# Prep stage of the graph kernel: edge counts shared between VectorE and ScalarE, and part of the position placement moved to GpSimd

A Trainium2 kernel in raw Bass, reviewed for correctness before it was run.

## The reference

~~~python
import numpy as np
import jax
import jax.numpy as jnp
def _softmax(x, axis=-1):
    return jax.nn.softmax(x, axis=axis)
def _gelu(x):
    return jax.nn.gelu(x, approximate=True)
def _silu(x):
    return jax.nn.silu(x)
def _sigmoid(x):
    return jax.nn.sigmoid(x)
def _layernorm(x, axis=-1, eps=1e-05):
    m = jnp.mean(x, axis=axis, keepdims=True)
    v = jnp.var(x, axis=axis, keepdims=True)
    return (x - m) / jnp.sqrt(v + eps)
def _scatter_add(tgt, idx, src, axis=0):
    return tgt.at[idx].add(src)
def _segment_sum(src, seg, n):
    return jax.ops.segment_sum(src, seg, n)
kernel_name = 'mk_gnn_resnorm_d2_gnn_r32_97d25c'
def setup_inputs(seed: int=0):
    np.random.seed(seed)
    _w = jnp.asarray
    def _rec_inputs():
        import jax
        import jax.numpy as jnp
        _gk = jax.random.key(seed)
        x = -0.0002117 + 1 * jax.random.normal(jax.random.fold_in(_gk, 1), (3125, 256), jnp.float32)
        src = jax.random.randint(jax.random.fold_in(_gk, 2), (50000,), 0, 3125, jnp.int32)
        dst = jax.random.randint(jax.random.fold_in(_gk, 3), (50000,), 0, 3125, jnp.int32)
        _o = jnp.argsort(dst, stable=True)
        src = src[_o]
        dst = dst[_o]
        edge_weight = jax.random.uniform(jax.random.fold_in(_gk, 13), (50000,), jnp.float32, 0.0, 1)
        return (x, src, dst, edge_weight)
    x, src, dst, edge_weight = _rec_inputs()
    def _L0_gnn_setup():
        import jax, jax.numpy as jnp
        import numpy as np
        N = 3125
        E = 100000
        F_IN = 256
        F_OUT = 256
        key = jax.random.key(seed)
        k1, k2, k3, k4, k5 = jax.random.split(key, 5)
        x = jax.random.normal(k1, (N, F_IN), dtype=jnp.float32)
        edge_row = jax.random.randint(k2, (E,), 0, N, dtype=jnp.int32)
        edge_col = jax.random.randint(k3, (E,), 0, N, dtype=jnp.int32)
        edge_val = jax.random.uniform(k4, (E,), dtype=jnp.float32)
        W = jax.random.normal(k5, (2 * F_IN, F_OUT), dtype=jnp.float32) * (1.0 / np.sqrt(2 * F_IN))
        b = jnp.zeros((F_OUT,), dtype=jnp.float32)
        return {'x': x, 'edge_row': edge_row, 'edge_col': edge_col, 'edge_val': edge_val, 'W': W, 'b': b}
    _L0_gnn_all = _L0_gnn_setup()
    _L0_gnn_in = {k: v for k, v in _L0_gnn_all.items() if k in ('W', 'b')}
    del _L0_gnn_all
    def _L1_gnn_setup():
        import jax, jax.numpy as jnp
        import numpy as np
        N = 50000
        D = 256
        H = 8
        C = D // H
        E = 12500
        NEG_SLOPE = 0.2
        def _gatv2_layer(x, src, dst, Wl, Wr, att, b):
            n = x.shape[0]
            xl = (x @ Wl).reshape(n, H, C)
            xr = (x @ Wr).reshape(n, H, C)
            e = jax.nn.leaky_relu(xl[src] + xr[dst], NEG_SLOPE)
            score = jnp.einsum('ehc,hc->eh', e, att)
            smax = jax.ops.segment_max(score, dst, num_segments=n)
            ex = jnp.exp(score - smax[dst])
            denom = jax.ops.segment_sum(ex, dst, num_segments=n)
            alpha = ex / jnp.maximum(denom[dst], 1e-16)
            out = jax.ops.segment_sum(alpha[:, :, None] * xl[src], dst, num_segments=n)
            return out.reshape(n, H * C) + b
        key = jax.random.key(seed)
        ks = jax.random.split(key, 12)
        inp = {'edge_index': jax.random.randint(ks[0], (2, E), 0, N, dtype=jnp.int64) if jax.config.jax_enable_x64 else jax.random.randint(ks[0], (2, E), 0, N), 'node_embedding': jax.random.normal(ks[1], (N, D), jnp.float32) * 0.1}
        for i in range(2):
            inp[f'Wl{i}'] = jax.random.normal(ks[2 + 4 * i], (D, D), jnp.float32) / np.sqrt(D).astype(np.float32)
            inp[f'Wr{i}'] = jax.random.normal(ks[3 + 4 * i], (D, D), jnp.float32) / np.sqrt(D).astype(np.float32)
            inp[f'att{i}'] = jax.random.normal(ks[4 + 4 * i], (H, C), jnp.float32) / np.sqrt(C).astype(np.float32)
            inp[f'b{i}'] = jnp.zeros((D,), jnp.float32)
        return inp
    _L1_gnn_all = _L1_gnn_setup()
    _L1_gnn_in = {k: v for k, v in _L1_gnn_all.items() if k in ('Wl0', 'Wr0', 'att0', 'b0', 'Wl1', 'Wr1', 'att1', 'b1')}
    del _L1_gnn_all
    return {'x': x, 'src': src, 'dst': dst, 'edge_weight': edge_weight, 'L0_gnn_W': _L0_gnn_in['W'], 'L0_gnn_b': _L0_gnn_in['b'], 'L1_gnn_Wl0': _L1_gnn_in['Wl0'], 'L1_gnn_Wr0': _L1_gnn_in['Wr0'], 'L1_gnn_att0': _L1_gnn_in['att0'], 'L1_gnn_b0': _L1_gnn_in['b0'], 'L1_gnn_Wl1': _L1_gnn_in['Wl1'], 'L1_gnn_Wr1': _L1_gnn_in['Wr1'], 'L1_gnn_att1': _L1_gnn_in['att1'], 'L1_gnn_b1': _L1_gnn_in['b1']}
def reference(x, src, dst, edge_weight, L0_gnn_W, L0_gnn_b, L1_gnn_Wl0, L1_gnn_Wr0, L1_gnn_att0, L1_gnn_b0, L1_gnn_Wl1, L1_gnn_Wr1, L1_gnn_att1, L1_gnn_b1):
    import jax
    import jax.numpy as jnp
    def _L0_gnn_ref(x, edge_row, edge_col, edge_val, W, b):
        import jax, jax.numpy as jnp
        import numpy as np
        N = 3125
        E = 100000
        F_IN = 256
        F_OUT = 256
        gathered = edge_val[:, None] * x[edge_col]
        support = jax.ops.segment_sum(gathered, edge_row, num_segments=N)
        h = jnp.concatenate([x, support], axis=1)
        out = h @ W + b
        return jax.nn.relu(out)
    def _L1_gnn_ref(edge_index, node_embedding, Wl0, Wr0, att0, b0, Wl1, Wr1, att1, b1):
        import jax, jax.numpy as jnp
        import numpy as np
        N = 50000
        D = 256
        H = 8
        C = D // H
        E = 12500
        NEG_SLOPE = 0.2
        def _gatv2_layer(x, src, dst, Wl, Wr, att, b):
            n = x.shape[0]
            xl = (x @ Wl).reshape(n, H, C)
            xr = (x @ Wr).reshape(n, H, C)
            e = jax.nn.leaky_relu(xl[src] + xr[dst], NEG_SLOPE)
            score = jnp.einsum('ehc,hc->eh', e, att)
            smax = jax.ops.segment_max(score, dst, num_segments=n)
            ex = jnp.exp(score - smax[dst])
            denom = jax.ops.segment_sum(ex, dst, num_segments=n)
            alpha = ex / jnp.maximum(denom[dst], 1e-16)
            out = jax.ops.segment_sum(alpha[:, :, None] * xl[src], dst, num_segments=n)
            return out.reshape(n, H * C) + b
        n = node_embedding.shape[0]
        loops = jnp.arange(n, dtype=edge_index.dtype)
        src = jnp.concatenate([edge_index[0], loops])
        dst = jnp.concatenate([edge_index[1], loops])
        x = node_embedding
        for Wl, Wr, att, b in ((Wl0, Wr0, att0, b0), (Wl1, Wr1, att1, b1)):
            tmp = _gatv2_layer(x, src, dst, Wl, Wr, att, b)
            x = x + jax.nn.gelu(tmp, approximate=False)
        return x
    edge_index = jnp.stack([src, dst])
    x = _layernorm(x + _L0_gnn_ref(x, src, dst, edge_weight, L0_gnn_W, L0_gnn_b), axis=-1)
    x = _layernorm(x + _L1_gnn_ref(edge_index, x, L1_gnn_Wl0, L1_gnn_Wr0, L1_gnn_att0, L1_gnn_b0, L1_gnn_Wl1, L1_gnn_Wr1, L1_gnn_att1, L1_gnn_b1), axis=-1)
    return x
_drawn_inputs = setup_inputs
def setup_inputs(seed=0):
    import zlib
    import numpy as np
    out = dict(_drawn_inputs(seed))
    spreads = {'L0_gnn_b': (0.0, 0.1), 'L1_gnn_b0': (0.0, 0.1), 'L1_gnn_b1': (0.0, 0.304)}
    factors = {}
    for name, (base, spread) in spreads.items():
        noise = np.random.default_rng([zlib.crc32(name.encode()), seed]).standard_normal(out[name].shape)
        drawn = base * np.exp(spread * noise) if base else spread * noise
        out[name] = jnp.asarray(drawn.astype(out[name].dtype))
    for name, factor in factors.items():
        out[name] = (out[name] * factor).astype(out[name].dtype)
    return out
~~~

## The kernel before

This version passed the check below.

Parts that the change does not touch are left out, as marked.

~~~python
import concourse.bass as bass
from concourse import mybir
from contextlib import ExitStack
FP32 = mybir.dt.float32
BF16 = mybir.dt.bfloat16
I32 = mybir.dt.int32
ALU = mybir.AluOpType
ACT = mybir.ActivationFunctionType
AX = mybir.AxisListType.X
P = 128
N, D, H, E = 3125, 256, 8, 50000
C = D // H
NT = -(-N // P)
NP = NT * P
TAIL = N - (NT - 1) * P
NB = -(-E // P)
EB = NB + 1
EP = EB * P
G = 4
PAIRS = (NB + 2 * NT - 1) // 2
NI = -(-2 * PAIRS // G) * G
NG = NI // G
IR = NI // G
K = P // H
WG = K // G
NW = -(-NI // K)
RING = 3 * WG
LAG = 2 * WG - 2
LINE = H * (K + 1) + P
NJ = NT - 1
VS = EB // G + NJ
XW = D + H
RW = D + 2 * H
UW = D + 1
PW3 = 3 * D // 2
BIG = 1.0e30
NO_EDGE_DST = float(NP + 800)
NOWHERE = 5000.0
SKIP = 60000.0
PIECES = 5
SLOPE = 0.2
EPS = 1e-5
LAST_EDGES = E - (P - 1) * EB
class Chain:
    def __init__(self, eng, sem, base=0):
        self.eng, self.sem, self.n = eng, sem, base
    def __call__(self, ins):
# ... lines 48 to 50 left out
def build(nc, x, src, dst, edge_weight, W0, b0, gat, out):
    top = ExitStack()
    def sb(name, shape, dt):
        return top.enter_context(nc.sbuf_tensor(name, shape, dt))
    def dram(name, shape, dt):
        return nc.dram_tensor(name, shape, dt)
# ... lines 57 to 66 left out
    def stage():
# ... lines 68 to 75 left out
        def sem(name):
            sems.append(nc.alloc_semaphore(name=f"s{k}_{name}"))
            return sems[-1]
        ps = lambda name, shape: ctx.enter_context(nc.psum_tensor(f"p{k}_{name}", shape, FP32))
        return ctx, sem, ps
    with top:
# ... lines 82 to 101 left out
        X = sb("X", [P, NT * D], FP32)
        Xv = X[:, :].rearrange("p (t d) -> p t d", d=D)
        gath = sb("gath", [P, RING * G * RW], FP32)
        ROWS = gath[:, :].rearrange("p (i w) -> p i w", w=RW)
        node = sb("node", [P, NT * (RW + PW3)], FP32)
        ACC = node[:, 0:NT * RW].rearrange("p (t w) -> p t w", t=NT)
        PARTS3 = node[:, NT * RW:].bitcast(BF16).rearrange("p (t c w) -> p t c w", t=NT, c=3)
        XL = node[:, NT * (RW + PW3 - D):].rearrange("p (t w) -> p t w", t=NT)
        SUP = node[:, 0:NT * D].rearrange("p (t d) -> p t d", t=NT)
        WGT = node[:, NT * RW:NT * RW + NI]
        POSI = node[:, NT * RW + NI:NT * RW + 2 * NI].bitcast(I32)
        NLOC = sb("NLOC", [P, NI], FP32)
        END = sb("END", [P, NI], FP32)
        SRCI = sb("SRCI", [P, NI], I32)
        JROW = sb("JROW", [1, P], I32)
        JP = sb("JP", [1, NI // 2], I32)
        FIRST = sb("FIRST", [P, P], FP32)
        RST = sb("RST", [P, NW, P + 1], FP32)
        OWN = sb("OWN", [P, NT, H], FP32)
        LBC = sb("LBC", [P, 4, G * P], BF16)
        HOTS = sb("HOTS", [P, 2, G * P], FP32)
        OHT = HOTS
        EDGE_HOTS = HOTS[:, :, :].rearrange("p s n -> p (s n)").bitcast(BF16).rearrange("p (s n) -> p s n", s=4)
        OH = sb("OH", [P, 2, G, P], FP32)
        work = sb("work", [P, 2 * G * D + 2 * G * (D + H)], FP32)
        T = work[:, 2 * G * D:].rearrange("p (s w) -> p s w", s=2)
        WB = sb("WB", [P, 4 * D], FP32)
        VEC = sb("VEC", [P, 3, D], FP32)
        STATS = sb("STATS", [P, NT, 8], FP32)
        MOM = sb("MOM", [P, NT, 2], FP32)
        RSTD = sb("RSTD", [P, NT, 2], FP32)
        x1_d = dram("x1", [NP, D], FP32)
        X1 = gath[:, 0:NT * D].rearrange("p (t d) -> p t d", d=D)
        WA = sb("WA", [P, 2 * H], FP32)[:, :].rearrange("p (k h) -> p k h", k=2)
        W0S = work[:, 4 * D:8 * D]
        TURNED = node[:, 9984:9984 + NT * D].rearrange("p (t d) -> p t d", d=D)
        ctx, sem, ps = stage()
        with ctx:
            M = node[:, 0:NT * EB]
            CUM = gath[:, 0:NT * EB]
# ... lines 142 to 144 left out
            WL = tmp_w[:, 2 * EB:3 * EB]
            SF = tmp_w[:, 3 * EB:4 * EB]
            DF = tmp_w[:, 4 * EB:5 * EB]
            PV = tmp_w[:, 5 * EB:6 * EB]
            BK = tmp_w[:, 6 * EB:7 * EB]
            POS = tmp_w[:, 7 * EB:8 * EB]
            JUNK = tmp_w[:, 8 * EB:9 * EB]
            NX = tmp_w[:, 9 * EB:10 * EB]
            RESET = tmp_w[:, 0:NI]
            small = ctx.enter_context(nc.sbuf_tensor("prep_small", [P, 640], FP32))
            before, down, up = RST[:, 0, 0:P], RST[:, 1, 0:P], RST[:, 2, 0:P]
            RT = small[:, 8:8 + NT]
            CD = small[:, 40:40 + NT + NJ]
            OFF = small[:, 96:96 + NT]
            BI = small[:, 128:128 + NJ].bitcast(I32)
            BI2 = small[:, 160:160 + NJ].bitcast(I32)
            FB = small[:, 192:192 + NJ]
            SLOTS = small[:, 224:224 + NJ]
            HALFI = small[:, 256:256 + NJ].bitcast(I32)
            HALF2 = small[:, 288:288 + NJ].bitcast(I32)
            S2 = small[:, 320:320 + NJ]
            OFS = small[:, 352:352 + NJ]
            DOF = small[:, 384:384 + NJ]
            VB = small[:, 416:416 + NJ]
            VBI = small[:, 448:448 + NJ].bitcast(I32)
            VBJ = small[:, 480:480 + NJ].bitcast(I32)
            JC = small[:, 512:512 + G + 1]
            JI = small[:, 520:520 + G + 1].bitcast(I32)
            BIX = small[:, 528:528 + G].bitcast(I32)
            BF = small[:, 536:536 + G]
            J128 = small[:, 544:544 + G]
            LE = small[:, 552:552 + G]
            PAST = JUNK[:, 0:G * NJ].rearrange("p (g j) -> p g j", g=G)
# ... lines 178 to 181 left out
            XTP = HOTS[:, :, :].rearrange("p s n -> p (s n)")[:, 0:2 * D].rearrange("p (s d) -> p s d", s=2)
            PS, PD, PP, PW, PV2, PN, VAL, ST, RS, LC, EN = rows[:11]
            LB16 = ctx.enter_context(nc.sbuf_tensor("loc16", [P, G, P], BF16))
            TI = FIRST[:, :].bitcast(I32)
            psum_off = ps("off", [P, 512])
            psum_bnd = ps("bnd", [P, 512])
            psum_edge = ps("edge", [P, 512])
            psum_pos = ps("pos", [P, 512])
            psum_tr = [ps(f"tr{k}", [P, 512]) for k in range(4)]
            pad_set, x_loaded, dst_in, src_in, w_in = sem("pad_set"), sem("x_loaded"), sem("dst_in"), sem("src_in"), sem("w_in")
            consts, chain = sem("consts"), sem("chain")
            dst_ready, edge_ready, edges_ready, edges_stored, zeros_stored = (
                sem("dst_ready"), sem("edge_ready"), sem("edges_ready"), sem("edges_stored"), sem("zeros_stored"))
            counts_ready, bounds_ready, ranks_ready, offsets_ready, placed, pos_summed, pos_ready, pos_stored = (
                sem("counts_ready"), sem("bounds_ready"), sem("ranks_ready"), sem("offsets_ready"), sem("placed"), sem("pos_summed"),
                sem("pos_ready"), sem("pos_stored"))
            steps_ready, steps_stored, steps_back = sem("steps_ready"), sem("steps_stored"), sem("steps_back")
            visits_ready, visits_stored, visits_back = sem("visits_ready"), sem("visits_stored"), sem("visits_back")
            first_in, rows_in, rows_ready, pos_in, skips_ready = sem("first_in"), sem("rows_in"), sem("rows_ready"), sem("pos_in"), sem("skips_ready")
            w0_in, x_turned, x_flat, x_prod, x_kept = sem("w0_in"), sem("x_turned"), sem("x_flat"), sem("x_prod"), sem("x_kept")
            loc_stored, trans, evac, evac_act = sem("loc_stored"), sem("trans"), sem("evac"), sem("evac_act")
            MANY = 112
            PART_B = 22
            def load_edges(eng, tile, flat, done):
                eng.dma_start(tile[0:MANY, :], flat[0:MANY * EB].rearrange("(p c) -> p c", c=EB)).then_inc(done, 16)
                eng.dma_start(tile[MANY:P - 1, :], flat[MANY * EB:(P - 1) * EB].rearrange("(p c) -> p c", c=EB)).then_inc(done, 16)
                eng.dma_start(tile[P - 1:P, 0:LAST_EDGES], flat[(P - 1) * EB:E].rearrange("(a c) -> a c", a=1)).then_inc(done, 16)
            with nc.Block() as block:
                @block.sync
                def _(sp):
# ... lines 212 to 217 left out
                    sp.wait_ge(edges_ready, 1)
                    for arr, flat in ((DF, dst_d), (PV, prev_d), (NX, next_d), (SF, src_d)):
                        sp.dma_start(whole(flat), arr).then_inc(edges_stored, 16)
                    sp.wait_ge(w_in, 48)
# ... lines 222 to 226 left out
                    sp.dma_start(step_d[0, 0:NI].rearrange("(g p) -> p g", p=IR), JI[0:IR, 0:G],
                                 allow_slow_non_contiguous=True).then_inc(steps_stored, 16)
                    sp.wait_ge(steps_stored, 16)
                    sp.dma_start(JP[0:1, :], step_d[:, 0:NI].rearrange("a (c two) -> a c two", two=2)[:, :, 0],
                                 allow_slow_non_contiguous=True).then_inc(steps_back, 16)
                    sp.wait_ge(pos_ready, 1)
                    sp.dma_start(whole(pos_d), POS).then_inc(pos_stored, 16)
# ... lines 234 to 236 left out
                    sp.dma_start(step_d[0, NI:].rearrange("(p a) -> p a", a=1), JI[:, G:G + 1],
                                 allow_slow_non_contiguous=True).then_inc(visits_stored, 16)
                    sp.wait_ge(visits_stored, 16)
                    sp.dma_start(JROW[0:1, :], step_d[:, NI:]).then_inc(visits_back, 16)
# ... lines 241 to 248 left out
                def _(pool):
                    IMP = dict(allow_small_or_imprecise_dtypes=True)
# ... lines 251 to 253 left out
                    pool.memset(up, 0.0).then_inc(consts, 1)
                    pool.memset(ones[:, :], 1.0).then_inc(consts, 1)
                    pool.iota(tile_no[:, :], pattern=[[1, NT]], base=0, channel_multiplier=0, **IMP).then_inc(consts, 1)
                    pool.iota(iota_row[:, :], pattern=[[1, P]], base=0, channel_multiplier=0, **IMP).then_inc(consts, 1)
                    pool.iota(iota_p[:, :], pattern=[[0, 1]], base=0, channel_multiplier=1, **IMP).then_inc(consts, 1)
                    pool.iota(step_no[:, :], pattern=[[IR, G]], base=0, channel_multiplier=1, **IMP).then_inc(consts, 1)
                    pool.wait_ge(consts, 9)
                    pool.affine_select(out=down, in_=down, compare_op=ALU.not_equal, fill=1.0, base=1,
                                       pattern=[[-1, P]], channel_multiplier=1).then_inc(consts, 1)
                    pool.affine_select(out=up, in_=up, compare_op=ALU.not_equal, fill=1.0, base=-1,
                                       pattern=[[-1, P]], channel_multiplier=1).then_inc(consts, 1)
                    pool.affine_select(out=ident[:, :], in_=ident[:, :], compare_op=ALU.not_equal, fill=1.0, base=0,
                                       pattern=[[-1, P]], channel_multiplier=1).then_inc(consts, 1)
                    pool.affine_select(out=before, in_=before, compare_op=ALU.is_ge, fill=1.0, base=0,
                                       pattern=[[-1, P]], channel_multiplier=1).then_inc(consts, 1)
                    pool.wait_ge(edges_stored, 5 * 16)
                    pool.wait_ge(steps_ready, 2)
                    pool.nop(nofuse=True)
                    for row, flat in ((PD, dst_d), (PV2, prev_d), (PN, next_d), (PS, src_d), (PW, w_d)):
                        for g in range(G):
                            pool.indirect_dma_start(row[:, g, :], None, flat[:, :],
                                                    bass.IndirectOffsetOnAxis(BIX[0:IR, g:g + 1], 0)).then_inc(rows_in, 16)
                    pool.wait_ge(pos_stored, 16)
                    pool.nop(nofuse=True)
                    for g in range(G):
                        pool.indirect_dma_start(PP[:, g, :], None, pos_d[:, :],
                                                bass.IndirectOffsetOnAxis(BIX[0:IR, g:g + 1], 0)).then_inc(pos_in, 16)
                @block.vector
                def _(dve):
                    link = Chain(dve, chain)
                    dve.memset(DIi, int(NO_EDGE_DST)).then_inc(pad_set, 1)
                    dve.memset(SIi, NP).then_inc(pad_set, 1)
                    dve.memset(WL, 0.0).then_inc(pad_set, 1)
                    dve.memset(X[:, (NT - 1) * D:], 0.0).then_inc(pad_set, 1)
                    dve.memset(gath[:, 0:UW], 0.0).then_inc(pad_set, 1)
                    link(dve.memset(CD, 0.0))
                    dve.wait_ge(dst_in, 48)
                    dve.tensor_copy(DF, DIi).then_inc(dst_ready, 1)
                    dve.wait_ge(dst_ready, 1)
                    for j in range(NJ):
                        link(dve.tensor_scalar(JUNK, DF, float(P * (j + 1)), 0.0, ALU.is_lt, ALU.add,
                                               accum_out=CD[:, NT + j:NT + j + 1]))
                    dve.tensor_copy(JUNK[:, 0:1], DF[:, 0:1]).then_inc(counts_ready, 1)
                    dve.tensor_copy(PV[:, 1:EB], DF[:, 0:EB - 1])
                    dve.tensor_copy(NX[:, 0:EB - 1], DF[:, 1:EB])
                    dve.wait_ge(src_in, 48)
                    dve.tensor_copy(SF, SIi)
# ... lines 301 to 303 left out
                    dve.memset(PV[0:1, 0:1], -1.0).then_inc(edges_ready, 1)
                    link(dve.tensor_scalar(DIi, SIi, 7, None, ALU.arith_shift_right))
                    link(dve.tensor_copy(BK, DIi))
                    dve.wait_ge(consts, 13)
                    dve.tensor_scalar(minus_p[:, :], iota_p[:, :], -1.0, None, ALU.mult)
                    dve.wait_ge(bounds_ready, 1)
                    link(dve.tensor_copy(BI, psum_bnd[:, NJ:2 * NJ]))
                    link(dve.tensor_scalar(BI2, BI, 7, None, ALU.arith_shift_right))
                    link(dve.tensor_copy(FB, BI2))
                    link(dve.tensor_scalar(SLOTS, FB, 2.0, None, ALU.add))
                    link(dve.tensor_tensor(SLOTS[:, 1:NJ], SLOTS[:, 1:NJ], FB[:, 0:NJ - 1], ALU.subtract))
                    link(dve.tensor_copy(HALFI, SLOTS))
                    link(dve.tensor_scalar(HALF2, HALFI, 1, None, ALU.arith_shift_right))
                    link(dve.tensor_copy(SLOTS, HALF2))
                    link(dve.tensor_tensor_scan(S2, ones[:, 0:NJ], SLOTS, 0.0, ALU.mult, ALU.add))
                    link(dve.tensor_scalar(S2, S2, 2.0, None, ALU.mult))
                    link(dve.tensor_tensor(OFS, FB, S2, ALU.subtract))
                    link(dve.tensor_copy(DOF[:, 0:1], OFS[:, 0:1]))
                    link(dve.tensor_tensor(DOF[:, 1:NJ], OFS[:, 1:NJ], OFS[:, 0:NJ - 1], ALU.subtract))
                    for g in range(G):
                        link(dve.tensor_scalar(PAST[:, g, :], S2, step_no[:, g:g + 1], 0.0,
                                               ALU.is_le, ALU.add, accum_out=JC[:, g:g + 1]))
                    link(dve.tensor_tensor(PAST, PAST, DOF.unsqueeze(1).broadcast_to([P, G, NJ]), ALU.mult))
                    link(dve.tensor_reduce(LE, PAST, AX, ALU.add))
                    link(dve.tensor_tensor(BF, step_no[:, :], LE, ALU.add))
                    dve.tensor_scalar(BF, BF, float(EB - 1), None, ALU.min).then_inc(steps_ready, 1)
                    dve.wait_ge(steps_ready, 1)
                    dve.tensor_copy(BIX, BF).then_inc(steps_ready, 1)
                    dve.tensor_copy(JI[:, 0:G], JC[:, 0:G]).then_inc(steps_ready, 1)
                    dve.tensor_scalar(J128, JC[:, 0:G], float(P), None, ALU.mult)
                    Mv = M.rearrange("p (k c) -> p k c", c=EB)
                    dve.tensor_copy(psum_edge[:, 100:101], ones[:, 0:1])
                    link(dve.tensor_copy(psum_edge[:, 64:64 + NT], tile_no[:, :]))
                    link(dve.tensor_tensor(Mv, BK.unsqueeze(1).broadcast_to([P, NT, EB]),
                                           psum_edge[:, 64:64 + NT].unsqueeze(2).broadcast_to([P, NT, EB]), ALU.is_equal))
                    dve.wait_ge(zeros_stored, 2 * 16)
                    link(dve.tensor_tensor_scan(CUM, psum_edge[:, 100:101].broadcast_to([P, NT * EB]), M, 0.0, ALU.mult, ALU.add))
                    CUMv = CUM.rearrange("p (k c) -> p k c", c=EB)
                    ends = CUMv[:, :, EB - 1]
                    link(dve.tensor_copy(CD[:, 1:NT], ends[:, 0:NT - 1]))
                    dve.tensor_tensor(RT, ends, CD[:, 0:NT], ALU.subtract).then_inc(ranks_ready, 1)
                    dve.wait_ge(offsets_ready, 1)
                    link(dve.scalar_tensor_tensor(OFF, psum_off[:, 0:NT], -1.0, CD[:, 0:NT], ALU.add, ALU.subtract))
                    for k in range(NT):
                        dve.scalar_tensor_tensor(CUMv[:, k, :], CUMv[:, k, :], OFF[:, k:k + 1], Mv[:, k, :], ALU.add, ALU.mult).then_inc(placed, 1)
                    dve.wait_ge(rows_in, 20 * 16)
                    for g in range(G):
                        ins = dve.tensor_scalar(LC[:, g, :], PD[:, g, :], J128[0:IR, g:g + 1], None, ALU.subtract)
                    link(ins)
                    link(dve.tensor_scalar(VAL, LC, 0.0, None, ALU.is_ge))
                    link(dve.scalar_tensor_tensor(VAL, LC, float(P), VAL, ALU.is_lt, ALU.mult))
                    dve.wait_ge(pos_summed, 1)
                    dve.tensor_copy(POS, psum_pos[:, 0:EB]).then_inc(pos_ready, 1)
# ... lines 357 to 361 left out
                    dve.scalar_tensor_tensor(PV2, LC, NOWHERE, VAL, ALU.add, ALU.mult)
                    link(dve.scalar_tensor_tensor(PS, PS, -float(NP), VAL, ALU.add, ALU.mult))
                    dve.tensor_scalar(PS, PS, float(NP), None, ALU.add)
                    link(dve.tensor_scalar(PV2, PV2, -1.0, NOWHERE, ALU.mult, ALU.add))
                    dve.tensor_copy(LB16[0:IR, :, :], LC).then_inc(rows_ready, 1)
                    link(dve.tensor_copy(VBI, psum_bnd[:, 0:NJ]))
                    link(dve.tensor_scalar(VBJ, VBI, 9, None, ALU.arith_shift_right))
                    link(dve.tensor_copy(VB, VBJ))
                    link(dve.tensor_tensor(VB, VB, tile_no[:, 1:NT], ALU.add))
                    link(dve.tensor_scalar(JUNK[:, 0:NJ], VB, iota_p[:, 0:1], 0.0,
                                           ALU.is_le, ALU.add, accum_out=JC[:, G:G + 1]))
                    dve.tensor_copy(JI[:, G:G + 1], JC[:, G:G + 1]).then_inc(visits_ready, 1)
                    dve.wait_ge(pos_in, 4 * 16)
# ... lines 375 to 379 left out
                    link(dve.tensor_copy(T[:, 0, 0:P], TI))
                    dve.tensor_scalar(FIRST[:, :], T[:, 0, 0:P], float(P), None, ALU.mult)
                    dve.wait_ge(trans, 6)
                    dve.tensor_copy(POSI, psum_tr[1][:, 0:NI]).then_inc(evac, 1)
                @block.scalar
                def _(act):
                    act.wait_ge(pad_set, 2)
                    load_edges(act, SIi, src, src_in)
                    act.dma_start(W0B.rearrange("p (k n) -> p k n", k=2), W0[2 * P:4 * P, :].rearrange("(k p) n -> p k n", p=P)).then_inc(w0_in, 16)
                    act.wait_ge(pad_set, 4)
                    act.dma_start(Xv[:, 0:NT - 1, :], x[0:(NT - 1) * P, :].rearrange("(t p) d -> p t d", p=P)).then_inc(x_loaded, 16)
                    act.dma_start(Xv[0:TAIL, NT - 1, :], x[(NT - 1) * P:N, :]).then_inc(x_loaded, 16)
                    def flat(t):
                        act.wait_ge(x_turned, t + 1)
                        if t >= 2:
                            act.wait_ge(x_prod, t - 1)
                        act.activation(XTP[:, t % 2, :], psum_tr[t % 2][:, 0:D], ACT.Copy).then_inc(x_flat, 1)
                    flat(0)
                    for t in range(NT):
# ... lines 399 to 407 left out
                def _(pe):
# ... lines 409 to 424 left out
                            ins.then_inc(x_prod, 1)
                    pe.wait_ge(consts, 11)
                    pe.wait_ge(dst_ready, 1)
                    pe.matmul(psum_edge[:, 0:1], down, DF[:, EB - 1:EB], start=True, stop=True)
                    pe.matmul(psum_edge[:, 1:2], up, DF[:, 0:1], start=True, stop=True).then_inc(edge_ready, 1)
                    pe.wait_ge(counts_ready, 1)
                    pe.matmul(psum_bnd[:, NJ:2 * NJ], ones[:, :], CD[:, NT:NT + NJ], start=True, stop=True).then_inc(bounds_ready, 1)
                    pe.wait_ge(consts, 12)
                    pe.wait_ge(x_loaded, 32)
                    pe.wait_ge(w0_in, 16)
                    turn(0)
                    by_weights(0, PART_B)
                    pe.wait_ge(consts, 13)
                    pe.wait_ge(ranks_ready, 1)
                    pe.matmul(psum_off[:, 0:NT], before, RT, start=True, stop=False)
                    pe.matmul(psum_off[:, 0:NT], ones[:, :], CD[:, 0:NT], start=False, stop=True)
                    pe.matmul(psum_bnd[:, 0:NJ], ones[:, :], CD[:, 1:1 + NJ], start=True, stop=True).then_inc(offsets_ready, 1)
                    CUMv = CUM.rearrange("p (k c) -> p k c", c=EB)
                    for k in range(NT):
                        pe.wait_ge(placed, k + 1)
                        ins = pe.matmul(psum_pos[:, 0:EB], ident[:, :], CUMv[:, k, :], start=(k == 0), stop=(k == NT - 1))
                    ins.then_inc(pos_summed, 1)
                    by_weights(PART_B, NT)
                    pe.wait_ge(x_kept, NT)
                    pe.wait_ge(rows_ready, 1)
                    for k, row in enumerate((PV2, PS, PW, RS, EN, PP)):
# ... lines 451 to 459 left out
        with ctx:
            U = gath[:, 0:4 * G * UW].rearrange("p (s g w) -> p s g w", s=4, g=G)
# ... lines 462 to 465 left out
            RESET = work[:, 0:NI]
            LOWC = work[:, NI:NI + NW]
            LINES = work[0:NW, 512:512 + LINE]
            NEAR = work[0:NW, 496:497]
            NO_EDGE = T[0:1, 1, 0:XW]
            RX = gath[:, 4 * G * UW:4 * G * UW + NW * P]
            FULL = NI // K
            BANKS = -(-NW // 4)
# ... lines 474 to 483 left out
            SPARE = ctx.enter_context(nc.sbuf_tensor("spare", [P, NG], FP32))
            scattered = [sem(f"scattered{k}") for k in range(4)]
            AT = 4 * G * UW + NT * D
            BY_NODE = gath[:, AT:AT + G * P].bitcast(BF16).rearrange("p (s n) -> p s n", s=2)
            BY_EDGE = gath[:, AT + G * P:AT + 2 * G * P].bitcast(BF16).rearrange("p (s n) -> p s n", s=2)
            APART = work[:, 2 * G * D:2 * G * D + G * P]
# ... lines 490 to 492 left out
            with nc.Block() as block:
# ... lines 494 to 524 left out
                def _(dve):
# ... lines 526 to 545 left out
                    def own_weights():
                        WT = OH[:, 1].rearrange("p (k d) q -> p k (d q)", k=2)
# ... lines 548 to 552 left out
                        dve.tensor_reduce(WA, WT.rearrange("p k (h c) -> p k h c", c=C), AX, ALU.add)
                    def scale(q):
                        dve.wait_ge(exp_ready, q + 1)
                        for g in (2, 3):
# ... lines 557 to 633 left out
                def _(act):
                    for q in range(NG):
# ... lines 636 to 662 left out
                        if q >= 2:
                            act.wait_ge(edge_kept[q % 2], 16 * (q // 2))
                        act.activation(BY_EDGE[:, q % 2, :], APART, ACT.Relu, bias=ones[:, 0:1], scale=-1.0).then_inc(edge_hot, 1)
                @block.gpsimd
                def _(pool):
# ... lines 668 to 679 left out
        with ctx:
            U = gath[:, 0:4 * G * UW].rearrange("p (s g w) -> p s g w", s=4, g=G)
            LS = ctx.enter_context(nc.sbuf_tensor("src_local", [P, 2, G], FP32))
# ... lines 683 to 738 left out
        XT = gath[:, 8 * D:12 * D].rearrange("p (s w) -> p s w", s=2)
        REST = OH[:, :, :, :].rearrange("p s g n -> p (s g n)").rearrange("p (s d) -> p s d", s=4)
# ... lines 741 to 754 left out
        with ctx:
            psum_x, psum_o, psum_l = [[ps(f"{n}{k}", [P, 512]) for k in range(2)] for n in "xol"]
            BORDER = (0, 4, 8, 12, 16, 20, 25)
            PARTS = len(BORDER) - 1
            LEAD = BORDER[2]
            DEEP = 6
# ... lines 761 to 764 left out
            LR = gath[:, 0:2 * DEEP * XW].rearrange("p (s k w) -> p s k w", s=DEEP, k=2)
            XTX = gath[:, 2 * DEEP * XW:2 * DEEP * XW + 2 * D].rearrange("p (s w) -> p s w", s=2)
            FREE = 4 * G * UW + NT * D
            ZR = gath[:, FREE:FREE + DEEP * XW].rearrange("p (s h c) -> p s h c", s=DEEP, h=H)
# ... lines 769 to 779 left out
            with nc.Block() as block:
# ... lines 781 to 794 left out
                def _(pool):
                    CLEAR = {18: slice(0, 9), 20: slice(9, 17), 22: slice(17, NT)}
# ... lines 797 to 907 left out
        for layer, (_, _, _, bias) in enumerate(gat):
            ctx, sem, ps = stage()
            with ctx:
# ... lines 911 to 914 left out
                BY_ROW = FINAL = turned[:, 0:P]
                rows = turned[:, P:]
                EXPS = factors[:, 0:P].rearrange("p (k h) -> p k h", h=H)
                KX = H * (K + 1)
                LASTS, FIRSTS = rows[0:1, 0:KX], rows[0:1, KX:2 * KX]
                CARRIED, FACTOR, HANDED = rows[:, 2 * KX:2 * KX + 2], rows[:, 2 * KX + 2:2 * KX + 2 + H], rows[:, 2 * KX:2 * KX + 2 + H]
                def own_buf(name, shape):
                    return ctx.enter_context(nc.sbuf_tensor(f"{name}{layer}", shape, FP32))
                SC = own_buf("scores", [P, 2, H, K])
                FWD = own_buf("forward", [P, P + 1])
                BWD = own_buf("backward", [P, P + 1])
                SHIFTED = own_buf("shifted", [P, K, H])
                CR = own_buf("carries", [P, 2 + H])
                GROW = own_buf("grow", [P, H])
                LN = own_buf("lines", [1, 2, LINE])
                line = own_buf("line", [1, 2 * (KX + 6) + 2 * P + H])
                NEXT = KX + 4
                RUNS, BACKS = line[0:1, 0:KX], line[0:1, NEXT:NEXT + KX]
                BOTH = line[0:1, 0:2 * (NEXT + 2)].rearrange("p (b w) -> p b w", b=2)[:, :, 0:KX].rearrange("p b (h k) -> p b h k", h=H)[:, :, :, 0:K]
                ENDS = line[0:1, 2 * NEXT + 4:2 * NEXT + 4 + 2 * P]
                DROP = line[0:1, 2 * NEXT + 4 + 2 * P:2 * NEXT + 4 + 2 * P + H]
# ... lines 936 to 955 left out
                STEPS = NG + LAG // 2 + 1
                END_OF_ROWS = NG - 2 * WG
# ... lines 958 to 970 left out
                def weigh(eng, q, g0, g1, by):
                    R = slots(q, g0, g1)[:, :, 0:D].rearrange("p g (h c) -> p g h c", h=H)
                    return eng.tensor_tensor(R, R, by.unsqueeze(3).broadcast_to([P, g1 - g0, H, C]), ALU.mult)
                with nc.Block() as block:
                    @block.sync
                    def _(sp):
# ... lines 977 to 984 left out
                        def ahead(sp):
                            sp.dma_start(VEC[:, 0, :], bias.rearrange("(a n) -> a n", a=1).broadcast_to([P, D])).then_inc(next_in, 16)
                            if layer < len(gat) - 1:
                                Wl, Wr, att = gat[layer + 1][0:3]
# ... lines 989 to 1007 left out
                        sp.dma_start(XL, tab_d[0:NP, 0:D].rearrange("(t p) d -> p t d", p=P)).then_inc(rows_back, 16)
                        sp.wait_ge(next_in, 64 if layer < len(gat) - 1 else 16)
                        sp.wait_ge(rows_back, 16)
                    @block.gpsimd
# ... lines 1012 to 1026 left out
                    def _(pe):
# ... lines 1028 to 1043 left out
                        for t in range(STEPS):
# ... lines 1045 to 1069 left out
                            if u is not None:
                                pe.wait_ge(copied, u + 1)
                                pe.transpose(CARRIED[:, 0:1], ENDS[:, 0:P], ident[0:1, 0:1])
                                pe.transpose(CARRIED[:, 1:2], ENDS[:, P:2 * P], ident[0:1, 0:1])
                                pe.matmul(FACTOR, LN[0:1, u % 2, KX:KX + P], DROP, start=True, stop=True).then_inc(grow_ready, 1)
                            u = chunk_at(t, 0)
                            if u is not None:
# ... lines 1077 to 1081 left out
                    def _(dve):
# ... lines 1083 to 1088 left out
                        def product(q):
                            if q == WG * (NW - 1):
                                dve.memset(SC[:, (NW - 1) % 2, :, G * groups(NW - 1):], -BIG)
                            SLOPES = VEC[:, 2, :].rearrange("p (h c) -> p h c", h=H)
                            LAST = Tv[:, q % 2, G - 1, :, 0:C]
# ... lines 1094 to 1113 left out
                        def carry(u):
                            LOWS = LN[0:1, u % 2, 0:KX]
# ... lines 1116 to 1131 left out
                        def shift(u):
                            n = G * groups(u)
                            TOP = FINAL.rearrange("p (h k) -> p k h", h=H)[:, 0:n, :]
# ... lines 1135 to 1146 left out
                        def grow(u, tile):
                            R = ACC[:, bass.ds(tile, 1), 0:D].rearrange("p a (h c) -> p (a h) c", h=H)
                            S = ACC[:, bass.ds(tile, 1), D:XW].rearrange("p a h -> p (a h)")
# ... lines 1150 to 1153 left out
                        def next_weights():
                            WT = LBC[:, :, :].rearrange("p s n -> p (s n)").bitcast(FP32)[:, 0:2 * D].rearrange("p (k d) -> p k d", k=2)
# ... lines 1156 to 1163 left out
                        for t in range(STEPS):
# ... lines 1165 to 1179 left out
                            for a in batch:
                                if a:
                                    add_sum(a - 1, 0, tiles)
                                last = a // WG == NW - 1
                                dve.wait_ge(exps, 2 * (a // WG) + (2 if last else 1))
                                weigh(dve, a, 2, G, slots(a, 2, G)[:, :, D:XW] if last else EXPS[:, G * (a % WG) + 2:G * (a % WG) + G, :]).then_inc(by_dve, 1)
                                if u is not None and a == batch[0]:
                                    carry(u)
# ... lines 1188 to 1203 left out
                    def _(act):
# ... lines 1205 to 1215 left out
                        def weigh_own(a):
                            act.wait_ge(exps, 2 * (a // WG) + 2)
                            for g in range(2):
                                R = slots(a, g, g + 1)[:, 0, :]
# ... lines 1220 to 1225 left out
                        def exponent(u):
                            n = G * groups(u)
                            act.wait_ge(shifted, 2 * u + 2)
                            if u < NW - 1:
                                act.activation(EXPS[:, 0:n, :], SHIFTED[:, 0:n, :], ACT.Exp).then_inc(exps, 1)
                            act.activation(at_chunk(u, n)[:, :, D:XW], SHIFTED[:, 0:n, :], ACT.Exp).then_inc(exps, 1 if u < NW - 1 else 2)
                        def rise(u):
                            act.wait_ge(handed, u + 1)
# ... lines 1234 to 1236 left out
                        def factor(u):
                            act.wait_ge(risen, u + 1)
                            act.activation(GROW[:, :], CR[:, 2:2 + H], ACT.Exp, scale=-1.0).then_inc(grown, 1)
                        act.wait_ge(set_up, 1)
                        relu(0)
# ... lines 1242 to 1260 left out
            with ctx:
                SW = work[:, 0:NT * H].rearrange("p (t h) -> p t h", h=H)
                DN, SHARE, EDGE = [work[:, k * NT * H:(k + 1) * NT * H].rearrange("p (t h) -> p t h", h=H) for k in (1, 2, 3)]
                kept = ps("kept", [P, 512])
                KEEP = kept[:, 0:NT * H].rearrange("p (t h) -> p t h", h=H)
                consts = ps("consts", [P, 512])
                BIAS, SLANT = consts[:, 0:D], consts[:, D:2 * D]
                top_ready, exps_ready, chain, shares_ready, own_ready, gelu_in, gelu_ready = (
                    sem("top_ready"), sem("exps_ready"), sem("chain"), sem("shares_ready"), sem("own_ready"), sem("gelu_in"), sem("gelu_ready"))
                BORDER = (0, 2, 6, 12, 18, 25) if layer < len(gat) - 1 else (0, 4, 10, 14, 20, 25)
# ... lines 1271 to 1292 left out
                def kept_part(dve, link, k):
                    A = ACC[:, span(k), 0:D]
                    link(dve.tensor_tensor(split(A), split(A), by_head(KEEP[:, span(k)]), ALU.mult))
                def merge(dve, link, k):
                    Y = XL[:, span(k)]
# ... lines 1298 to 1300 left out
                def own_parts(pool):
                    pool.wait_ge(shares_ready, 1)
                    for k in range(PIECES):
                        Y = XL[:, span(k)]
# ... lines 1305 to 1312 left out
                if layer < len(gat) - 1:
# ... lines 1314 to 1321 left out
                    DEEP = 6
                    GELUS = (0, 2, 7, 13)
# ... lines 1324 to 1326 left out
                    LR = part(0, 2 * DEEP * XW).rearrange("p (s k w) -> p s k w", s=DEEP, k=2)
                    ZR = part(2 * DEEP * XW, DEEP * XW).rearrange("p (s h c) -> p s h c", s=DEEP, h=H)
# ... lines 1329 to 1448 left out
                else:
# ... lines 1450 to 1453 left out
                    DEEP = 12
                    def joint(t):
                        return sums_x[t // 2 % 6][:, t % 2 * D:(t % 2 + 1) * D]
                    with nc.Block() as block:
# ... lines 1458 to 1471 left out
                        def _(act):
                            def root(k):
                                act.wait_ge(moments, k + 1)
                                act.activation(RSTD[:, span(k), 0], MOM[:, span(k), 1], ACT.Sqrt).then_inc(rooted, 1)
                            def scale(k):
                                act.wait_ge(turned_over, k + 1)
                                for t in range(BORDER[k], BORDER[k + 1]):
                                    act.activation(Xv[:, t, :], joint(t), ACT.Identity, bias=MOM[:, t, 1:2], scale=RSTD[:, t, 1:2]).then_inc(normed, 1)
                            exponents(act)
                            gelu(act, 0)
# ... lines 1482 to 1493 left out
                        def _(pe):
                            for t in range(NT):
# ... lines 1496 to 1502 left out
                                pe.wait_ge(gelu_ready, k + 1)
                                pe.matmul(joint(t), ident[:, :], XL[:, t, :], start=False, stop=True).then_inc(joined, 1)
                        @block.vector
                        def _(dve):
# ... lines 1507 to 1531 left out
_INS = ['x', 'src', 'dst', 'edge_weight', 'L0_gnn_W', 'L0_gnn_b', 'L1_gnn_Wl0', 'L1_gnn_Wr0', 'L1_gnn_att0', 'L1_gnn_b0',
        'L1_gnn_Wl1', 'L1_gnn_Wr1', 'L1_gnn_att1', 'L1_gnn_b1']
def kernel(**inputs):
# ... lines 1535 to 1539 left out
    for name in _INS:
        a = np.ascontiguousarray(inputs[name])
        arrays[f"in_{name}"] = a
        ins.append(nc.dram_tensor(f"in_{name}", a.shape, mybir.dt.from_np(a.dtype), kind="ExternalInput").ap())
    out = nc.dram_tensor("out_0", (N, D), FP32, kind="ExternalOutput").ap()
# ... lines 1545 to 1549 left out
~~~

## The change

The change shortens VectorE's critical path in the prep stage. ScalarE takes the upper 12 of the 24 threshold counts over `DF`, as a `Sign` activation against odd half-step thresholds with an accumulator output, and VectorE turns the signed sums back into counts when it reads `psum_bnd`. GpSimd places the last six of the 25 node tiles of `CUM` by an add and a multiply, while VectorE keeps the first 19. New semaphores join the shares before the matmuls that consume them.

~~~diff
--- before.py
+++ after.py
@@ -197,11 +197,17 @@
                 sem("pos_ready"), sem("pos_stored"))
             steps_ready, steps_stored, steps_back = sem("steps_ready"), sem("steps_stored"), sem("steps_back")
             visits_ready, visits_stored, visits_back = sem("visits_ready"), sem("visits_stored"), sem("visits_back")
             first_in, rows_in, rows_ready, pos_in, skips_ready = sem("first_in"), sem("rows_in"), sem("rows_ready"), sem("pos_in"), sem("skips_ready")
+            odd_set, cd_clear, act_counts, offs_ready, moved, placed_late = (
+                sem("odd_set"), sem("cd_clear"), sem("act_counts"), sem("offs_ready"), sem("moved"), sem("placed_late"))
             w0_in, x_turned, x_flat, x_prod, x_kept = sem("w0_in"), sem("x_turned"), sem("x_flat"), sem("x_prod"), sem("x_kept")
             loc_stored, trans, evac, evac_act = sem("loc_stored"), sem("trans"), sem("evac"), sem("evac_act")
             MANY = 112
+            HALF = NJ // 2
+            BY_DVE = 19
+            ODD = small[:, 560:560 + NJ - HALF]
+            JUNK2 = node[:, 9984:9984 + EB]
             PART_B = 22
             def load_edges(eng, tile, flat, done):
                 eng.dma_start(tile[0:MANY, :], flat[0:MANY * EB].rearrange("(p c) -> p c", c=EB)).then_inc(done, 16)
                 eng.dma_start(tile[MANY:P - 1, :], flat[MANY * EB:(P - 1) * EB].rearrange("(p c) -> p c", c=EB)).then_inc(done, 16)
@@ -256,8 +262,9 @@
                     pool.iota(tile_no[:, :], pattern=[[1, NT]], base=0, channel_multiplier=0, **IMP).then_inc(consts, 1)
                     pool.iota(iota_row[:, :], pattern=[[1, P]], base=0, channel_multiplier=0, **IMP).then_inc(consts, 1)
                     pool.iota(iota_p[:, :], pattern=[[0, 1]], base=0, channel_multiplier=1, **IMP).then_inc(consts, 1)
                     pool.iota(step_no[:, :], pattern=[[IR, G]], base=0, channel_multiplier=1, **IMP).then_inc(consts, 1)
+                    pool.iota(ODD, pattern=[[2 * P, NJ - HALF]], base=2 * P * (HALF + 1) - 1, channel_multiplier=0, **IMP).then_inc(odd_set, 1)
                     pool.wait_ge(consts, 9)
                     pool.affine_select(out=down, in_=down, compare_op=ALU.not_equal, fill=1.0, base=1,
                                        pattern=[[-1, P]], channel_multiplier=1).then_inc(consts, 1)
                     pool.affine_select(out=up, in_=up, compare_op=ALU.not_equal, fill=1.0, base=-1,
@@ -272,8 +279,15 @@
                     for row, flat in ((PD, dst_d), (PV2, prev_d), (PN, next_d), (PS, src_d), (PW, w_d)):
                         for g in range(G):
                             pool.indirect_dma_start(row[:, g, :], None, flat[:, :],
                                                     bass.IndirectOffsetOnAxis(BIX[0:IR, g:g + 1], 0)).then_inc(rows_in, 16)
+                    CUMv, Mv = CUM.rearrange("p (k c) -> p k c", c=EB), M.rearrange("p (k c) -> p k c", c=EB)
+                    pool.wait_ge(offs_ready, 1)
+                    for k in range(BY_DVE, NT):
+                        pool.tensor_scalar(CUMv[:, k, :], CUMv[:, k, :], OFF[:, k:k + 1], None, ALU.add).then_inc(moved, 1)
+                    for k in range(BY_DVE, NT):
+                        pool.wait_ge(moved, k - BY_DVE + 1)
+                        pool.tensor_tensor(CUMv[:, k, :], CUMv[:, k, :], Mv[:, k, :], ALU.mult).then_inc(placed_late, 1)
                     pool.wait_ge(pos_stored, 16)
                     pool.nop(nofuse=True)
                     for g in range(G):
                         pool.indirect_dma_start(PP[:, g, :], None, pos_d[:, :],
@@ -286,12 +300,13 @@
                     dve.memset(WL, 0.0).then_inc(pad_set, 1)
                     dve.memset(X[:, (NT - 1) * D:], 0.0).then_inc(pad_set, 1)
                     dve.memset(gath[:, 0:UW], 0.0).then_inc(pad_set, 1)
                     link(dve.memset(CD, 0.0))
+                    dve.nop(nofuse=True).then_inc(cd_clear, 1)
                     dve.wait_ge(dst_in, 48)
                     dve.tensor_copy(DF, DIi).then_inc(dst_ready, 1)
                     dve.wait_ge(dst_ready, 1)
-                    for j in range(NJ):
+                    for j in range(HALF):
                         link(dve.tensor_scalar(JUNK, DF, float(P * (j + 1)), 0.0, ALU.is_lt, ALU.add,
                                                accum_out=CD[:, NT + j:NT + j + 1]))
                     dve.tensor_copy(JUNK[:, 0:1], DF[:, 0:1]).then_inc(counts_ready, 1)
                     dve.tensor_copy(PV[:, 1:EB], DF[:, 0:EB - 1])
@@ -306,9 +321,10 @@
                     link(dve.tensor_copy(BK, DIi))
                     dve.wait_ge(consts, 13)
                     dve.tensor_scalar(minus_p[:, :], iota_p[:, :], -1.0, None, ALU.mult)
                     dve.wait_ge(bounds_ready, 1)
-                    link(dve.tensor_copy(BI, psum_bnd[:, NJ:2 * NJ]))
+                    dve.tensor_copy(BI[:, 0:HALF], psum_bnd[:, NJ:NJ + HALF])
+                    link(dve.tensor_scalar(BI[:, HALF:], psum_bnd[:, NJ + HALF:2 * NJ], 0.5, float(P * EB // 2), ALU.mult, ALU.add))
                     link(dve.tensor_scalar(BI2, BI, 7, None, ALU.arith_shift_right))
                     link(dve.tensor_copy(FB, BI2))
                     link(dve.tensor_scalar(SLOTS, FB, 2.0, None, ALU.add))
                     link(dve.tensor_tensor(SLOTS[:, 1:NJ], SLOTS[:, 1:NJ], FB[:, 0:NJ - 1], ALU.subtract))
@@ -343,9 +359,10 @@
                     link(dve.tensor_copy(CD[:, 1:NT], ends[:, 0:NT - 1]))
                     dve.tensor_tensor(RT, ends, CD[:, 0:NT], ALU.subtract).then_inc(ranks_ready, 1)
                     dve.wait_ge(offsets_ready, 1)
                     link(dve.scalar_tensor_tensor(OFF, psum_off[:, 0:NT], -1.0, CD[:, 0:NT], ALU.add, ALU.subtract))
-                    for k in range(NT):
+                    dve.nop(nofuse=True).then_inc(offs_ready, 1)
+                    for k in range(BY_DVE):
                         dve.scalar_tensor_tensor(CUMv[:, k, :], CUMv[:, k, :], OFF[:, k:k + 1], Mv[:, k, :], ALU.add, ALU.mult).then_inc(placed, 1)
                     dve.wait_ge(rows_in, 20 * 16)
                     for g in range(G):
                         ins = dve.tensor_scalar(LC[:, g, :], PD[:, g, :], J128[0:IR, g:g + 1], None, ALU.subtract)
@@ -388,8 +405,14 @@
                     act.dma_start(W0B.rearrange("p (k n) -> p k n", k=2), W0[2 * P:4 * P, :].rearrange("(k p) n -> p k n", p=P)).then_inc(w0_in, 16)
                     act.wait_ge(pad_set, 4)
                     act.dma_start(Xv[:, 0:NT - 1, :], x[0:(NT - 1) * P, :].rearrange("(t p) d -> p t d", p=P)).then_inc(x_loaded, 16)
                     act.dma_start(Xv[0:TAIL, NT - 1, :], x[(NT - 1) * P:N, :]).then_inc(x_loaded, 16)
+                    act.wait_ge(odd_set, 1)
+                    act.wait_ge(cd_clear, 1)
+                    act.wait_ge(dst_ready, 1)
+                    for j in range(HALF, NJ):
+                        act.activation(JUNK2, DF, ACT.Sign, bias=ODD[:, j - HALF:j - HALF + 1], scale=-2.0,
+                                       accum_out=CD[:, NT + j:NT + j + 1]).then_inc(act_counts, 1)
                     def flat(t):
                         act.wait_ge(x_turned, t + 1)
                         if t >= 2:
                             act.wait_ge(x_prod, t - 1)
@@ -427,8 +450,9 @@
                     pe.wait_ge(dst_ready, 1)
                     pe.matmul(psum_edge[:, 0:1], down, DF[:, EB - 1:EB], start=True, stop=True)
                     pe.matmul(psum_edge[:, 1:2], up, DF[:, 0:1], start=True, stop=True).then_inc(edge_ready, 1)
                     pe.wait_ge(counts_ready, 1)
+                    pe.wait_ge(act_counts, NJ - HALF)
                     pe.matmul(psum_bnd[:, NJ:2 * NJ], ones[:, :], CD[:, NT:NT + NJ], start=True, stop=True).then_inc(bounds_ready, 1)
                     pe.wait_ge(consts, 12)
                     pe.wait_ge(x_loaded, 32)
                     pe.wait_ge(w0_in, 16)
@@ -440,9 +464,12 @@
                     pe.matmul(psum_off[:, 0:NT], ones[:, :], CD[:, 0:NT], start=False, stop=True)
                     pe.matmul(psum_bnd[:, 0:NJ], ones[:, :], CD[:, 1:1 + NJ], start=True, stop=True).then_inc(offsets_ready, 1)
                     CUMv = CUM.rearrange("p (k c) -> p k c", c=EB)
                     for k in range(NT):
-                        pe.wait_ge(placed, k + 1)
+                        if k < BY_DVE:
+                            pe.wait_ge(placed, k + 1)
+                        else:
+                            pe.wait_ge(placed_late, k - BY_DVE + 1)
                         ins = pe.matmul(psum_pos[:, 0:EB], ident[:, :], CUMv[:, k, :], start=(k == 0), stop=(k == NT - 1))
                     ins.then_inc(pos_summed, 1)
                     by_weights(PART_B, NT)
                     pe.wait_ge(x_kept, NT)
~~~

## The check

The check is the build for the chip, then a run in the instruction-level simulator with its race detector on. The run must end, and the outputs must be finite and agree with the reference within bounds. The ways it can end:

A. it passes
B. a data race: two accesses to the same memory (SBUF, PSUM or DRAM) that nothing orders, a PSUM bank conflict among them
C. a semaphore race: a wait that different increments can meet, or an increment or clear that is not ordered with a wait and can change what the wait sees
D. deadlock or hang: instructions wait on each other for ever, whether the build finds the cycle, the simulator stops, or the run times out
E. NaN or inf turns up in an output or on the way
F. wrong values: finite, but they differ from the reference by more than the check allows
G. a read of memory that was never written or still holds another tile's data, or an access out of bounds
H. the build refuses the kernel: no space, an operand or instruction that the hardware rules do not allow, or a check of the builder such as low-precision accumulation
I. the chip stops the program with an error

## The review, before the run

The sizes used below are NT=25, NJ=24, HALF=12, EB=392 and NI=440.

**Numerics of the counts.** `ODD` is an iota with base 256·13−1 = 3327 and step 256. Column j−12 therefore holds 256(j+1)−1, up to 6143. `Sign(-2*DF + ODD)` is +1 exactly when DF < 128(j+1). Its argument is odd, so it is never zero.

Each partition sums to 2·count−392, and the ones matmul gives 2·total−50176. `0.5` and `float(P * EB // 2)` = 25088 recover the total exactly. The pads of 4000 exceed the largest threshold, 3072, and are counted as −1, which the formula expects. All values are small integers, exact in fp32, and convert cleanly into `BI`. The `link` on the second `BI` write also covers the first, because the engine completes in order.

**CD.** VectorE clears it under `link`, and the `nop` that raises `cd_clear` stands behind that link's wait. The increment therefore follows completion of the memset and not merely its dispatch. ScalarE waits for `cd_clear`, `odd_set` and `dst_ready`. The two engines then write disjoint columns, NT..NT+11 and NT+12..NT+23. TensorE waits for `counts_ready` and for `act_counts` at 12, and there are exactly 12 increments.

**ODD.** It occupies columns 560..571 of `small`, which is 640 wide. The last visible neighbour, `LE`, ends at 556.

**JUNK2.** It is node columns 9984..10375. `M` ends at 9800, so the two do not meet. It does overlap the first two tiles of `TURNED`. Any product that could be put there follows TensorE's `act_counts` wait, since `turn(0)` comes later in TensorE's program. The 12 activations overwrite `JUNK2` with no wait between them. These are in-order writes on one engine and the data is never read. A detector that treats same-engine write-after-write as unordered would object here.

**DF.** ScalarE is a new reader. Everything VectorE does after `bounds_ready` is ordered behind it through TensorE. GpSimd's gathers wait for `steps_ready`, which comes later still.

**CUM, M, OFF.** The scan, `M` and `OFF` are all linked before the `offs_ready` nop, so GpSimd sees finished data. VectorE touches k<19 and GpSimd k≥19, which are disjoint slices. GpSimd's in-place multiply waits for `moved` at k−18, and the count comes only from its own ordered adds. TensorE waits for `placed` up to 19 and `placed_late` up to 6. (CUM+OFF)·M is the same arithmetic as before. All operands are in SBUF, as GpSimd requires.

**Reuse of M.** `WGT` and `POSI` lie at 6800..7679, inside M's tiles 17 to 19, and tile 19 is now read by GpSimd. `POSI` is written after `trans` reaches 6. TensorE's transposes follow all the `placed_late` waits in program order, so this reuse stays ordered. The `WGT` write is not shown, but it should depend on the same transposes.

**The row buffers.** `LC` and `VAL` are written after `rows_in`, possibly while GpSimd still reads `M`. The definition of `rows` is not shown. The gathered rows are filled while `M` is being made, so they cannot share its bytes. The VectorE-made rows come from the same list and probably do not either.

**Deadlock.** ScalarE issues its loads, then counts, then runs `flat(0)`. TensorE waits for the counts before `turn(0)`, so there is no cycle. GpSimd issues all 20 row gathers before it waits for `offs_ready`. VectorE's path to that point needs nothing later from GpSimd. `pos_summed` → `pos_ready` → `pos_stored` then follows `placed_late`.

**Semaphores.** Each of the six new ones has a single incrementing engine. The stage then holds about 46, well under 256.

**Build.** Slices and shapes agree. The bias is a [P,1] fp32 SBUF operand, and the outputs and accumulator are fp32.

The least trusted place is the unwaited rewriting of `JUNK2`, followed by the unseen placement of the row buffers against GpSimd's late reads of `M`.

A 0.78, B 0.11, C 0.02, D 0.02, E 0.01, F 0.03, G 0.01, H 0.02, I 0.00

Forecast: A

## The result

The version failed with a data race.

~~~text
RaceCondition: Single-core race (core 0)
WRITE(node) without proper synchronization with prior op WRITE(node) which is Activation instruction #7, but this WRITE is only synchronized with Activation instructions through #0.
Prior Instruction I-409 : ACT Activation wait:S[s1_dst_ready]>=1 out=[dt.float32@node_set+9984:[[16400, 128], [1, 392]], dt.float32@prep_small_set+77:[[640, 128], [1, 1]]] in=[dt.float32@work_set+1568:[[4160, 128], [1, 392]], dt.float32@prep_small_set+560:[[640, 128], [1, 1]], -2, 0] func=ActivationFunctionType.Sign  update:S[s1_act_counts]++1
Current Instruction I-410 : ACT Activation out=[dt.float32@node_set+9984:[[16400, 128], [1, 392]], dt.float32@prep_small_set+78:[[640, 128], [1, 1]]] in=[dt.float32@work_set+1568:[[4160, 128], [1, 392]], dt.float32@prep_small_set+561:[[640, 128], [1, 1]], -2, 0] func=ActivationFunctionType.Sign  update:S[s1_act_counts]++1
~~~

## The repair

A later version passed the same check. Against the failing version:

~~~diff
--- before.py
+++ after.py
@@ -200,19 +200,19 @@
             first_in, rows_in, rows_ready, pos_in, skips_ready = sem("first_in"), sem("rows_in"), sem("rows_ready"), sem("pos_in"), sem("skips_ready")
             odd_set, cd_clear, act_counts, offs_ready, moved, placed_late = (
                 sem("odd_set"), sem("cd_clear"), sem("act_counts"), sem("offs_ready"), sem("moved"), sem("placed_late"))
             w0_in, x_turned, x_flat, x_prod, x_kept = sem("w0_in"), sem("x_turned"), sem("x_flat"), sem("x_prod"), sem("x_kept")
             loc_stored, trans, evac, evac_act = sem("loc_stored"), sem("trans"), sem("evac"), sem("evac_act")
             MANY = 112
             HALF = NJ // 2
             BY_DVE = 19
             ODD = small[:, 560:560 + NJ - HALF]
-            JUNK2 = node[:, 9984:9984 + EB]
+            JUNK2 = node[:, 9984:9984 + (NJ - HALF) * EB].rearrange("p (j c) -> p j c", c=EB)
             PART_B = 22
             def load_edges(eng, tile, flat, done):
                 eng.dma_start(tile[0:MANY, :], flat[0:MANY * EB].rearrange("(p c) -> p c", c=EB)).then_inc(done, 16)
                 eng.dma_start(tile[MANY:P - 1, :], flat[MANY * EB:(P - 1) * EB].rearrange("(p c) -> p c", c=EB)).then_inc(done, 16)
                 eng.dma_start(tile[P - 1:P, 0:LAST_EDGES], flat[(P - 1) * EB:E].rearrange("(a c) -> a c", a=1)).then_inc(done, 16)
             with nc.Block() as block:
                 @block.sync
                 def _(sp):
                     def whole(flat):
@@ -404,20 +404,21 @@
                     load_edges(act, SIi, src, src_in)
                     act.dma_start(W0B.rearrange("p (k n) -> p k n", k=2), W0[2 * P:4 * P, :].rearrange("(k p) n -> p k n", p=P)).then_inc(w0_in, 16)
                     act.wait_ge(pad_set, 4)
                     act.dma_start(Xv[:, 0:NT - 1, :], x[0:(NT - 1) * P, :].rearrange("(t p) d -> p t d", p=P)).then_inc(x_loaded, 16)
                     act.dma_start(Xv[0:TAIL, NT - 1, :], x[(NT - 1) * P:N, :]).then_inc(x_loaded, 16)
                     act.wait_ge(odd_set, 1)
                     act.wait_ge(cd_clear, 1)
                     act.wait_ge(dst_ready, 1)
                     for j in range(HALF, NJ):
-                        act.activation(JUNK2, DF, ACT.Sign, bias=ODD[:, j - HALF:j - HALF + 1], scale=-2.0,
+                        act.activation(JUNK2[:, j - HALF, :], DF, ACT.Sign, bias=ODD[:, j - HALF:j - HALF + 1], scale=-2.0,
                                        accum_out=CD[:, NT + j:NT + j + 1]).then_inc(act_counts, 1)
+                    act.wait_ge(act_counts, NJ - HALF)
                     def flat(t):
                         act.wait_ge(x_turned, t + 1)
                         if t >= 2:
                             act.wait_ge(x_prod, t - 1)
                         act.activation(XTP[:, t % 2, :], psum_tr[t % 2][:, 0:D], ACT.Copy).then_inc(x_flat, 1)
                     flat(0)
                     for t in range(NT):
                         if t + 1 < NT:
                             flat(t + 1)
~~~

## Which parts matter

Each of these was run through the same check:

- only the part of the repair at lines 209 to 209 (from `JUNK2 = node[:, 9984:9984 + EB]`) of the failing version: was refused by the build ("AssertionError: activation free size mismatch: AP[0] has 4704 elements per partition, AP[1] has 392 elements per partition /   line 1573, in kernel: build(nc, *ins[:6], gat, out) /   line 401, in build: @block.scalar")
- only the part of the repair at lines 413 to 415 (from `act.activation(JUNK2, DF, ACT.Sign, bias=ODD[:, j - HALF:j - HALF + 1]`) of the failing version: was refused by the build ("IndexError: too many indices for AP: access pattern is 2-dimensional, but 3 were indexed /   line 1574, in kernel: build(nc, *ins[:6], gat, out) /   line 401, in build: @block.scalar")

## Why

**The fault.** The twelve ScalarE counts all write one junk buffer. `JUNK2 = node[:, 9984:9984 + EB]` is defined once, and the loop `for j in range(HALF, NJ):` issues `act.activation(JUNK2, DF, ACT.Sign, ...)` with no wait inside it. The wanted result is the accumulator output in `CD`, one column per trip. The elementwise output is thrown away, but it is still a write of 392 columns to the same bytes on every trip.

**The two instructions in the message.** `CD` starts at column 40 of `small`, so trip j writes column 40+25+j. Column 77 is j=12 and column 78 is j=13. The bias operands agree: 560 is `ODD` column 0 and 561 is column 1. The pair is therefore the first and second trips, and both have `node_set+9984` over 392 columns as output.

**How the report comes about.** The first trip carries the wait on `s1_dst_ready` and raises `act_counts`. The second trip is printed with no wait. ScalarE has not waited for any of its own completions by then, and the detector says so: the write is "only synchronized with Activation instructions through #0", while the earlier write is #7. Issue order on ScalarE does not count as ordering for this pair. The rule is not the same for every engine: the two adjacent matmuls into `psum_off[:, 0:NT]` carry no wait between them and passed. The later `pe.wait_ge(act_counts, NJ - HALF)` orders TensorE behind all twelve trips, but it does not order one trip behind another.

The VectorE loop beside it has the same shape, with `JUNK` rewritten on every trip. There each trip is wrapped in `link(...)`.

**The repair.** `JUNK2` becomes twelve slices of 392 columns, and each trip writes `JUNK2[:, j - HALF, :]`. The range is 9984 to 14688, above the end of `M` at 9800 and inside the 16400 columns of `node`. No two trips share a byte any more, so the reported conflict is really gone and not merely hidden. The results do not change, because the bytes were never used.

The definition and the indexed call are one edit in two places. The definition alone makes the output 4704 elements against an input of 392, and the build refuses it. The call without the definition indexes a two-dimensional pattern with three indices and is refused too. Neither run reached the detector, so they show that the two lines need each other and nothing more.

**The added wait.** `act.wait_ge(act_counts, NJ - HALF)` stands after the loop, so it cannot order the second trip behind the first and does not remove the reported pair. It makes ScalarE wait for its own junk writes before `flat(0)`. The wider buffer now overlaps `TURNED` tiles 0 to 18, where the old one overlapped tiles 0 and 1.

TensorE already waits for all twelve counts before `turn(0)`, and `flat(0)` waits for `x_turned`. The same order may therefore already hold through TensorE. Lines 399 to 424 are partly left out, and the slices without the wait were not run, so whether the wait is needed is not settled.

**What has nothing to do with it.** The `Sign` arithmetic, the `BI` recovery, the semaphore counts and the GpSimd placement are untouched by the repair, and the repaired version passed.

A wait on the previous trip's `act_counts` inside the loop should also order the writes, at the price of running the trips one after another (not run).

## On a chip

No harm is to be expected from this pair, and only the checker objects. The overwritten bytes are never read as data, the `CD` columns are disjoint, and TensorE reads them only after `act_counts` has reached 12. This rests on the code and on the Trainium skill's "TensorE: Matmul & The Clock Gate", which calls the ScalarE queue strict FIFO; nothing shown was run on a chip.

## The review in hindsight

The review found the exact place and ranked it as the least trusted: "The 12 activations overwrite `JUNK2` with no wait between them." It then chose A and gave B 0.11. The step that went wrong is "These are in-order writes on one engine and the data is never read." That is a sound argument about the chip, but it was used to close a question about the race detector. The next sentence, "A detector that treats same-engine write-after-write as unordered would object here", posed the right question and left it unanswered.

The code held a strong hint. VectorE's count loop also rewrites a junk buffer, `JUNK`, with an accumulator output, and every trip is passed to `link(...)`. Those links would be needless if issue order on VectorE were enough. The `moved` waits that the same change puts on GpSimd, between its own adds and multiplies, point the same way.

The remark that the `link` on the second `BI` write covers the first is a different matter. There a wait follows the later completion, the two outputs are disjoint, and the repaired version passed with those lines.

The checks of the count arithmetic, `CD`, `CUM` and the semaphores hold up, since the repair leaves that code alone and passes.

## What to carry to other kernels

When work moves to another engine for the sake of its accumulator output, the discarded main output is still a write and needs its own bytes on each trip or a wait or an explicit drain between trips. Here the detector did not take issue order on ScalarE as ordering, even for two writes of data that nobody reads. If the loop being split links every trip on its old engine, ask what that link protected before leaving it out on the new one. An argument that a conflict is harmless on the chip does not answer whether the check accepts it.
